# A change to a kernel

A Trainium2 kernel in Tile for eight cores. Each change is traced through the code before it is run; then its result is given, and at the end why.

## The inputs

From the reference program:

~~~python
kernel_name = 'mk_rec_standalone_d1_rec_r8_8d88cc'
_drawn_inputs = setup_float32
def setup_float32(seed: int=0):
    np.random.seed(seed)
    _w = jnp.asarray
    def _rec_inputs():
        import jax
        import jax.numpy as jnp
        _rk = jax.random.key(0)
        r_x = -0.000125008 + 0.999885 * jax.random.normal(jax.random.fold_in(_rk, 1), (2048, 32, 64), jnp.float32)
        return r_x
    r_x = _rec_inputs()
    def _L0_rec_setup():
        import jax, jax.numpy as jnp
        import numpy as np
        B, N_FEAT, D = (2048, 32, 64)
        HID1, HID2, HOF = (1024, 512, 64)
        OUT = 1
        N_PAIRS = N_FEAT * (N_FEAT - 1) // 2
        EPS = 1e-05
        def _batchnorm(h, g, beta):
            m = jnp.mean(h, axis=0)
            v = jnp.var(h, axis=0)
            return g * (h - m) * jax.lax.rsqrt(v + EPS) + beta
        _IU, _JU = np.triu_indices(N_FEAT, k=1)
        key = jax.random.key(0)
        ks = jax.random.split(key, 16)
        s = 0.02
        return {'x': jax.random.normal(ks[0], (B, N_FEAT, D), dtype=jnp.float32), 'W1': jax.random.normal(ks[1], (N_FEAT * D, HID1), dtype=jnp.float32) * s, 'b1': jnp.zeros((HID1,), jnp.float32), 'g1': jnp.ones((HID1,), jnp.float32), 'beta1': jnp.zeros((HID1,), jnp.float32), 'W2': jax.random.normal(ks[2], (HID1, HID2), dtype=jnp.float32) * s, 'b2': jnp.zeros((HID2,), jnp.float32), 'g2': jnp.ones((HID2,), jnp.float32), 'beta2': jnp.zeros((HID2,), jnp.float32), 'W3': jax.random.normal(ks[3], (HID2, HOF), dtype=jnp.float32) * s, 'b3': jnp.zeros((HOF,), jnp.float32), 'Wc': jax.random.normal(ks[4], (HOF + N_PAIRS, OUT), dtype=jnp.float32) * s, 'bc': jnp.zeros((OUT,), jnp.float32)}
    _L0_rec_all = _L0_rec_setup()
    _L0_rec_in = {k: v for k, v in _L0_rec_all.items() if k in ('W1', 'b1', 'g1', 'beta1', 'W2', 'b2', 'g2', 'beta2', 'W3', 'b3', 'Wc', 'bc')}
    del _L0_rec_all
    return {'r_x': r_x, 'L0_rec_W1': _L0_rec_in['W1'], 'L0_rec_b1': _L0_rec_in['b1'], 'L0_rec_g1': _L0_rec_in['g1'], 'L0_rec_beta1': _L0_rec_in['beta1'], 'L0_rec_W2': _L0_rec_in['W2'], 'L0_rec_b2': _L0_rec_in['b2'], 'L0_rec_g2': _L0_rec_in['g2'], 'L0_rec_beta2': _L0_rec_in['beta2'], 'L0_rec_W3': _L0_rec_in['W3'], 'L0_rec_b3': _L0_rec_in['b3'], 'L0_rec_Wc': _L0_rec_in['Wc'], 'L0_rec_bc': _L0_rec_in['bc']}
def setup_float32(seed=0):
    import zlib
    import numpy as np
    out = dict(_drawn_inputs(seed))
    spreads = {'L0_rec_b1': (0.0, 2.0),
     'L0_rec_g1': (1.0, 0.6),
     'L0_rec_beta1': (0.0, 2.0),
     'L0_rec_b2': (0.0, 2.0),
     'L0_rec_g2': (1.0, 0.6),
     'L0_rec_beta2': (0.0, 0.8),
     'L0_rec_b3': (0.0, 2.0)}
    factors = {'L0_rec_W1': 2.777, 'L0_rec_W2': 2.77, 'L0_rec_W3': 2.716}
    for name, (base, spread) in spreads.items():
        noise = np.random.default_rng([zlib.crc32(name.encode()), seed]).standard_normal(out[name].shape)
        drawn = base * np.exp(spread * noise) if base else spread * noise
        out[name] = jnp.asarray(drawn.astype(out[name].dtype))
    for name, factor in factors.items():
        out[name] = (out[name] * factor).astype(out[name].dtype)
    return out
def setup_inputs():
    return {k: jnp.asarray(v).astype(jnp.bfloat16) for k, v in setup_float32(0).items()}
~~~

## The kernel

This version passes the check below.

~~~python
import numpy as np
import concourse.bass as bass
from concourse import mybir
F32 = mybir.dt.float32
BF = mybir.dt.bfloat16
ACTF = mybir.ActivationFunctionType
ALU = mybir.AluOpType
AX = mybir.AxisListType
B, NF, D = 2048, 32, 64
H1, H2, HOF = 1024, 512, 64
EPS = 1e-5
NA = 6
CA = NA * 128
def input_shard_spec():
    return {"r_x": (("core_a", "core_b", "hbm"), None, None)}
def _constants():
    iu, ju = np.triu_indices(NF, k=1)
    a = np.zeros((128, 4, 32), np.float32)
    b = np.zeros((128, 4, 32), np.float32)
    for p in range(496):
        a[p // 4, p % 4, iu[p]] = 1.0
        b[p // 4, p % 4, ju[p]] = 1.0
    r = np.arange(128)
    mask = (r[:, None] % 4 == r[None, :] % 4).astype(np.float32)
    ident = np.eye(128, dtype=np.float32)
    return np.concatenate([a.reshape(128, 128), b.reshape(128, 128), mask, ident], axis=1)
def kernel(tc, ins, outs):
    nc = tc.nc
    import ml_dtypes
    x = ins["r_x"].rearrange("b n d -> b (n d)")
    W1, W2, W3, Wc = (ins["L0_rec_" + n] for n in ("W1", "W2", "W3", "Wc"))
    const = nc.inline_tensor(_constants().astype(ml_dtypes.bfloat16), name="pair_consts")
    with tc.sbuf_pool(name="sb", bufs=1) as sb, tc.psum_pool(name="ps", bufs=1) as ps:
        def T(shape, dt, name, **kw):
            return sb.tile(shape, dt, name=name, **kw)
        def P(shape, tag, bufs, dt=F32):
            return ps.tile(shape, dt, name=tag, tag=tag, bufs=bufs)
        xr = [T([128, 4, 256], BF, "xr0"), T([128, 4, 256], BF, "xr1"), T([128, 8, 256], BF, "xr2")]
        xall = T([128, 8, 512], BF, "xall")
        xt = [T([128, 256, 2], BF, f"xt{t}") for t in range(8)]
        xp = [T([128, 256, 2], BF, f"xp{t}") for t in range(8)]
        pr = [T([128, 256, 2], BF, f"pr{t}") for t in range(8)]
        w1a = [T([128, 2, CA], BF, f"w1a{t}") for t in range(8)]
        w1b = T([128, 8, 2, H1 - CA], BF, "w1b")
        w2 = [T([128, 2, H2], BF, f"w2_{i}") for i in range(4)]
        w3 = T([128, 4, HOF], BF, "w3")
        wcb = T([128, HOF], BF, "wcb")
        wp = T([124, 4], BF, "wp")
        b3r = T([1, HOF], BF, "b3r")
        bcr = T([1, 1], BF, "bcr")
        cst = T([128, 512], BF, "cst")
        prow = T([36, 128], BF, "prow")
        par = T([128, 36], F32, "par")
        zero = T([128, 512], BF, "zero")
        h = [T([128, 256], BF, f"h{i}") for i in range(8)]
        hn = [T([128, 256], BF, f"hn{i}") for i in range(8)]
        h2 = [T([128, 256], BF, f"h2_{i}") for i in range(4)]
        h2s = [T([128, 256], BF, f"h2s{i}") for i in range(4)]
        groups = [(0, 3), (3, 6), (6, 7), (7, 8)]
        ugroups = [(0, 3), (3, 4)]
        st = [T([128, e - s, 6], F32, f"st{k}") for k, (s, e) in enumerate(groups + ugroups)]
        rv = [T([128, 8, (e - s) * 6], F32, f"rv{k}") for k, (s, e) in enumerate(groups + ugroups)]
        row = T([128, 64], BF, "row")
        rowA = T([32, 64], BF, "rowA")
        ones = T([128, 128], F32, "ones")
        onesb = T([128, 32], BF, "onesb")
        epsT = T([128, 1], F32, "epsT")
        with tc.manual_schedule(), tc.collective(
            replica_groups=[list(range(8))],
            shared_outs=[r[:] for r in rv] + [rowA[:]], sems=7,
        ) as cc:
            sy, ac, po = nc.sync, nc.scalar, nc.gpsimd
            def load_x(k, c0, g0, g1, eng):
                for q in range(4):
                    eng[q].dma_start(out=xr[k][32 * q:32 * q + 32, :, :],
                                     in_=x[32 * g0:32 * g1, 512 * q + c0:512 * q + c0 + 256].rearrange("(g p) k -> p g k", p=32))
            W1v = W1.rearrange("(q t j e) h -> q t j e h", q=4, t=8, j=32, e=2)
            def load_w1a(t, e, eng):
                eng.dma_start(out=w1a[t][:, e, :], in_=W1v[:, t, :, e, 0:CA])
            load_x(0, 0, 0, 4, [sy, ac, sy, ac])
            load_w1a(0, 0, sy)
            load_x(1, 0, 4, 8, [ac, sy, ac, ac])
            load_w1a(0, 1, sy)
            load_w1a(1, 0, sy)
            load_w1a(1, 1, sy)
            load_w1a(2, 0, sy)
            load_x(2, 256, 0, 8, [sy] * 4)
            load_w1a(2, 1, sy)
            for t in range(3, 8):
                load_w1a(t, 0, sy)
                load_w1a(t, 1, sy)
            nc.scalar.preload_act_table(ACTF.Sqrt)
            r0 = 0
            for nme, n in (("b1", 8), ("g1", 8), ("beta1", 8), ("b2", 4), ("g2", 4), ("beta2", 4)):
                po.dma_start(out=prow[r0:r0 + n, :], in_=ins["L0_rec_" + nme][:].rearrange("(r c) -> r c", c=128))
                r0 += n
            po.dma_start(out=wp[:], in_=Wc[HOF:HOF + 496, 0].rearrange("(p c) -> p c", c=4))
            po.dma_start(out=cst[:], in_=const[:, :])
            po.dma_start(out=wcb[:], in_=Wc[0:HOF, 0].unsqueeze(0).to_broadcast([128, HOF]))
            po.dma_start(out=w3[:], in_=W3.rearrange("(u p) j -> p u j", p=128))
            po.dma_start(out=b3r[:], in_=ins["L0_rec_b3"][:].unsqueeze(0))
            po.dma_start(out=bcr[:], in_=ins["L0_rec_bc"][:].unsqueeze(0))
            for q in range(4):
                for e in range(2):
                    sy.dma_start(out=w1b[32 * q:32 * q + 32, :, e, :],
                                 in_=W1v[q, :, :, e, CA:].rearrange("t j h -> j t h"))
            for i in range(4):
                sy.dma_start(out=w2[i][:], in_=W2[256 * i:256 * i + 256, :].rearrange("(c p) n -> p c n", p=128))
            nc.vector.memset(zero[:], 0.0)
            warm = P([128, 512], "z", 2)
            for i in range(7):
                nc.tensor.matmul(warm[:], lhsT=zero[:, 0:128], rhs=zero[:], start=True, stop=True)
            nc.vector.memset(ones[:], 1.0)
            nc.vector.memset(onesb[:], 1.0)
            nc.vector.memset(epsT[:], EPS)
            def xpose(t, k):
                g0, g1 = ((0, 4), (4, 8), (0, 8))[k]
                out = xt[t][:].rearrange("p b e -> p (b e)").bitcast(F32).rearrange("p (g b) -> p g b", g=8)
                nc.vector.transpose(out=out[:, g0:g1, :], in_=xr[k][:].bitcast(F32)[:, :, 32 * (t % 4):32 * (t % 4) + 32])
            def xpose_pairs(t):
                src = xall[:].bitcast(F32).rearrange("p g (n d) -> p g n d", n=8)[:, :, :, 4 * t:4 * t + 4]
                nc.vector.transpose(out=xp[t][:].rearrange("p b e -> p (b e)").bitcast(F32), in_=src)
            accA = [P([128, 2, 256], "acc", 5) for i in range(NA // 2)]
            def mmA(t, e, i, b0, b1):
                nc.tensor.matmul(accA[i // 2][:, i % 2, b0:b1], lhsT=w1a[t][:, e, 128 * i:128 * i + 128],
                                 rhs=xt[t][:, b0:b1, e], start=(t == 0 and e == 0 and i % 2 == 0 and b0 == 0),
                                 stop=(t == 7 and e == 1), skip_group_check=True)
            def pairs(t):
                z = P([128, 512], "z", 2)
                nc.tensor.matmul(z[:], lhsT=g[:], rhs=xp[t][:].rearrange("p b e -> p (b e)"), start=True, stop=True)
                nc.vector.tensor_tensor(out=pr[t][:].rearrange("p b e -> p (b e)"), in0=z[:],
                                        in1=xp[t][:].rearrange("p b e -> p (b e)"), op=ALU.mult)
            for t in range(4):
                xpose(t, 0)
            for i in range(NA):
                mmA(0, 0, i, 0, 128)
            for t in range(4):
                xpose(t, 1)
            for i in range(NA):
                mmA(0, 0, i, 128, 256)
            for t in range(4):
                for e in range(2):
                    if (t, e) != (0, 0):
                        for i in range(NA):
                            mmA(t, e, i, 0, 256)
            for t in range(4, 8):
                xpose(t, 2)
            nc.scalar.copy(xall[:, 0:4, 0:256], xr[0][:])
            nc.scalar.copy(xall[:, 4:8, 0:256], xr[1][:])
            nc.scalar.copy(xall[:, 0:4, 256:512], xr[2][:, 0:4, :])
            nc.scalar.copy(xall[:, 4:8, 256:512], xr[2][:, 4:8, :])
            pT = P([128, 36], "z", 2, BF)
            nc.tensor.transpose(pT[:], prow[:], cst[0:36, 384:420])
            nc.vector.tensor_copy(par[:], pT[:])
            a4 = T([124, 128, 4], BF, "a4")
            wb = T([124, 4, 128], BF, "wb")
            wb0 = T([124, 4, 32], BF, "wb0")
            g = T([128, 128], BF, "g")
            nc.gpsimd.tensor_copy(a4[:], cst[0:124, 0:128].unsqueeze(2).to_broadcast([124, 128, 4]))
            nc.gpsimd.tensor_tensor(out=wb0[:], in0=cst[0:124, 128:256].rearrange("p (c n) -> p c n", c=4),
                                    in1=wp[:].unsqueeze(2).to_broadcast([124, 4, 32]), op=ALU.mult)
            nc.gpsimd.tensor_copy(wb[:].rearrange("p c (n d) -> p (c n) d", d=4),
                                  wb0[:].rearrange("p c n -> p (c n)").unsqueeze(2).to_broadcast([124, 128, 4]))
            for t in range(8):
                xpose_pairs(t)
            w3m = T([128, 4, HOF], F32, "w3m")
            w3c = T([128, 4], F32, "w3c")
            gw = T([128, 4], F32, "gw")
            q4 = T([128, 4], F32, "q4")
            qs = T([128, 1], F32, "qs")
            bj = T([1, HOF], F32, "bj")
            s0 = T([1, 1], F32, "s0")
            c0 = T([128, 1], F32, "c0")
            nc.gpsimd.tensor_tensor(out=w3m[:], in0=w3[:], in1=wcb[:].unsqueeze(1).to_broadcast([128, 4, HOF]), op=ALU.mult)
            for e in range(2):
                for i in range(NA):
                    mmA(4, e, i, 0, 256)
            gp = P([128, 128], "z", 2)
            a4v = a4[:].rearrange("p (c n) d -> p c (n d)", c=4)
            for c in range(4):
                nc.tensor.matmul(gp[:], lhsT=a4v[:, c, :], rhs=wb[:, c, :], start=(c == 0), stop=(c == 3))
            nc.vector.tensor_tensor(out=g[:], in0=gp[:], in1=cst[:, 256:384], op=ALU.mult)
            for t in (5, 6):
                for e in range(2):
                    for i in range(NA):
                        mmA(t, e, i, 0, 256)
                    pairs(4 * (t - 5) + 2 * e)
                    pairs(4 * (t - 5) + 2 * e + 1)
            for i in range(NA):
                for e in range(2):
                    mmA(7, e, i, 0, 256)
            nc.vector.tensor_reduce(out=w3c[:], in_=w3m[:], axis=AX.X, op=ALU.add)
            nc.vector.scalar_tensor_tensor(out=bj[:], in0=b3r[:], scalar=1.0, in1=wcb[0:1, :], op0=ALU.mult, op1=ALU.mult, accum_out=s0[:])
            nc.vector.tensor_tensor(out=gw[:], in0=par[:, 28:32], in1=w3c[:], op=ALU.mult)
            nc.vector.scalar_tensor_tensor(out=q4[:], in0=par[:, 32:36], scalar=1.0, in1=w3c[:], op0=ALU.mult, op1=ALU.mult, accum_out=qs[:])
            nc.vector.tensor_tensor(out=s0[:], in0=s0[:], in1=bcr[:], op=ALU.add)
            nc.vector.tensor_tensor(out=qs[0:1, :], in0=qs[0:1, :], in1=s0[:], op=ALU.add)
            def relu_stats(psum_ap, bias, dst, stat):
                nc.scalar.activation(dst, psum_ap, ACTF.Relu, bias=bias)
                nc.vector.bn_stats(out=stat, in_=dst)
            def send(k):
                inc = cc.remote_dma_broadcast_einops(rv[k][:], st[k][:].rearrange("p i s -> p (i s)"), remote_sem=cc.sems[k],
                                                     repeat="R p f -> S p R f")
                cc.wait_inc(cc.sems[k], inc, acquire=[rv[k][:]])
            def aggregate(k, n):
                mv = T([128, n, 2], F32, f"mv{k}")
                sd = T([128, n], F32, f"sd{k}")
                for i in range(n):
                    nc.vector.bn_aggr(out=mv[:, i, :], in_=rv[k][:, :, 6 * i:6 * i + 6])
                nc.scalar.activation(sd[:], mv[:, :, 1], ACTF.Sqrt, bias=epsT[:], scale=1.0)
                return mv, sd
            def norm_group(k, i0, n):
                mv, sd = aggregate(k, n)
                rs = T([128, n], F32, f"rs{k}")
                a = T([128, n], F32, f"a{k}")
                c = T([128, n], F32, f"c{k}")
                nc.vector.reciprocal(out=rs[:], in_=sd[:])
                nc.vector.tensor_tensor(out=a[:], in0=rs[:], in1=par[:, 8 + i0:8 + i0 + n], op=ALU.mult)
                nc.vector.tensor_tensor(out=c[:], in0=mv[:, :, 0], in1=a[:], op=ALU.mult)
                nc.vector.tensor_tensor(out=c[:], in0=c[:], in1=par[:, 16 + i0:16 + i0 + n], op=ALU.subtract)
                for i in range(n):
                    nc.vector.tensor_scalar(out=hn[i0 + i][:], in0=h[i0 + i][:], scalar1=a[:, i:i + 1], scalar2=c[:, i:i + 1],
                                            op0=ALU.mult, op1=ALU.subtract)
            def norm_one(k, i):
                mv, sd = aggregate(k, 1)
                hg = T([128, 256], BF, f"hg{k}")
                rs = T([128, 1], F32, f"rs{k}")
                nc.vector.tensor_scalar(out=hg[:], in0=h[i][:], scalar1=mv[:, 0, 0:1], scalar2=par[:, 8 + i:9 + i],
                                        op0=ALU.subtract, op1=ALU.mult)
                nc.vector.reciprocal(out=rs[:], in_=sd[:])
                nc.vector.tensor_scalar(out=hn[i][:], in0=hg[:], scalar1=rs[:], scalar2=par[:, 16 + i:17 + i],
                                        op0=ALU.mult, op1=ALU.add)
            def passB(i, acc):
                for t in range(8):
                    for e in range(2):
                        nc.tensor.matmul(acc[:], lhsT=w1b[:, t, e, 128 * (i - NA):128 * (i - NA) + 128], rhs=xt[t][:, :, e],
                                         start=(t == 0 and e == 0), stop=(t == 7 and e == 1))
            for i in range(3):
                relu_stats(accA[i // 2][:, i % 2, :], par[:, i:i + 1], h[i][:], st[0][:, i, :])
            send(0)
            acc6 = P([128, 256], "acc", 5)
            passB(6, acc6)
            for i in range(3, 6):
                relu_stats(accA[i // 2][:, i % 2, :], par[:, i:i + 1], h[i][:], st[1][:, i - 3, :])
            send(1)
            acc7 = P([128, 256], "acc", 5)
            passB(7, acc7)
            norm_group(0, 0, 3)
            relu_stats(acc6[:], par[:, 6:7], h[6][:], st[2][:, 0, :])
            send(2)
            norm_group(1, 3, 3)
            accU = [P([128, 256], "acc", 5) for u in range(4)]
            def mmU(u, i):
                nc.tensor.matmul(accU[u][:], lhsT=w2[i // 2][:, i % 2, 128 * u:128 * u + 128], rhs=hn[i][:],
                                 start=(i == 0), stop=(i == 7))
            relu_stats(acc7[:], par[:, 7:8], h[7][:], st[3][:, 0, :])
            send(3)
            for i in range(6):
                for u in range(4):
                    mmU(u, i)
            cp = P([128, 1], "z", 2)
            nc.tensor.matmul(cp[:], lhsT=ones[:], rhs=qs[:], start=True, stop=True)
            norm_one(2, 6)
            for u in range(4):
                mmU(u, 6)
            nc.vector.tensor_copy(c0[:], cp[:])
            norm_one(3, 7)
            for u in range(4):
                mmU(u, 7)
            fin = P([128, 64], "fin", 1)
            def mmF(lhsT, rhs_of, start=False, stop=False):
                for c in range(4):
                    nc.tensor.matmul(fin[32 * c:32 * c + 32, :], lhsT=lhsT, rhs=rhs_of(c), start=start, stop=stop,
                                     tile_position=(0, 32 * c), skip_group_check=True)
            for u in range(3):
                relu_stats(accU[u][:], par[:, 24 + u:25 + u], h2[u][:], st[4][:, u, :])
            send(4)
            relu_stats(accU[3][:], par[:, 27:28], h2[3][:], st[5][:, 0, :])
            send(5)
            for t in range(8):
                for e in range(2):
                    mmF(onesb[:], lambda c: pr[t][:, 64 * c:64 * c + 64, e], start=(t == 0 and e == 0))
            for u in range(4):
                nc.vector.tensor_scalar(out=h2s[u][:], in0=h2[u][:], scalar1=gw[:, u:u + 1], scalar2=None, op0=ALU.mult)
            for k, (s, e) in ((4, ugroups[0]), (5, ugroups[1])):
                n = e - s
                mv, sd = aggregate(k, n)
                gm = T([128, n], BF, f"gm{k}")
                rs = T([128, n], BF, f"rs{k}")
                nc.vector.scalar_tensor_tensor(out=gm[:], in0=mv[:, :, 0], scalar=-1.0, in1=gw[:, s:e], op0=ALU.mult, op1=ALU.mult)
                with nc.allow_low_precision(reason="matmul operand"):
                    nc.vector.reciprocal(out=rs[:], in_=sd[:])
                for i in range(n):
                    l = rs[:, i:i + 1].to_broadcast([128, 32])
                    mmF(l, lambda c: h2s[s + i][:, 64 * c:64 * c + 64])
                    mmF(l, lambda c: gm[:, i:i + 1].to_broadcast([128, 64]), stop=(k == 5))
            nc.vector.tensor_scalar(out=row[:], in0=fin[:], scalar1=c0[:], scalar2=None, op0=ALU.add)
            inc = cc.remote_dma_broadcast_einops(rowA[:], row[0:128:32, :], remote_sem=cc.sems[6], repeat="R p f -> S (R p) f")
            cc.wait_inc(cc.sems[6], inc, acquire=[rowA[:]])
            nc.sync.dma_start(out=outs[0][:, 0].rearrange("(r f) -> r f", r=32), in_=rowA[:])
~~~

## The check

Each version is built for the chip and then run in the instruction-level simulator with its race detector on. The run must end, and the outputs must be finite and agree with the reference within bounds. A version can fail by a data race, a semaphore race, a deadlock, NaN or inf, wrong values, a read of memory that it has not written, or a refusal by the build. The simulator fills memory that was never written with NaN and refuses most reads of bytes that still belong to an earlier tile. Tile gives a tile its slot at its first write; tiles of one tag take their slots in the order in which the code first writes them, while other ready work may be reordered; a deadlock over slots is found when the kernel is built. The race detector takes semaphore waits and drains, with what follows from them, as order. Queue order serves between TensorE's matmuls and transposes, except in the row-tile case below; on another engine it does not order a compute instruction's write after an earlier compute instruction's read, whatever the distance. It also counts as data races, when nothing orders them, two engines on one PSUM bank and 32-partition quadrant, reads included; two matmuls from different row tiles of one tiling mode into one bank and quadrant; and two Pool instructions in which different Q7 cores both read or both write the same 16 partitions, the cores being counted from each operand's start partition. A wait on an engine's compute instruction covers its earlier compute instructions. Most reads of SBUF or PSUM bytes last written under another tensor's name are refused, padding included.

## Change 1, to the kernel above

~~~diff
--- before.py
+++ after.py
@@ -89,7 +89,7 @@
             for t in range(3, 8):
                 load_w1a(t, 0, sy)
                 load_w1a(t, 1, sy)
-            nc.scalar.preload_act_table(ACTF.Sqrt)
+            nc.scalar.preload_act_table(ACTF.Abs_reciprocal_sqrt)
             r0 = 0
             for nme, n in (("b1", 8), ("g1", 8), ("beta1", 8), ("b2", 4), ("g2", 4), ("beta2", 4)):
                 po.dma_start(out=prow[r0:r0 + n, :], in_=ins["L0_rec_" + nme][:].rearrange("(r c) -> r c", c=128))
@@ -202,19 +202,17 @@
                 inc = cc.remote_dma_broadcast_einops(rv[k][:], st[k][:].rearrange("p i s -> p (i s)"), remote_sem=cc.sems[k],
                                                      repeat="R p f -> S p R f")
                 cc.wait_inc(cc.sems[k], inc, acquire=[rv[k][:]])
-            def aggregate(k, n):
+            def aggregate(k, n, rdt=F32):
                 mv = T([128, n, 2], F32, f"mv{k}")
-                sd = T([128, n], F32, f"sd{k}")
+                rs = T([128, n], rdt, f"rs{k}")
                 for i in range(n):
                     nc.vector.bn_aggr(out=mv[:, i, :], in_=rv[k][:, :, 6 * i:6 * i + 6])
-                nc.scalar.activation(sd[:], mv[:, :, 1], ACTF.Sqrt, bias=epsT[:], scale=1.0)
-                return mv, sd
+                nc.scalar.activation(rs[:], mv[:, :, 1], ACTF.Abs_reciprocal_sqrt, bias=epsT[:], scale=1.0)
+                return mv, rs
             def norm_group(k, i0, n):
-                mv, sd = aggregate(k, n)
-                rs = T([128, n], F32, f"rs{k}")
+                mv, rs = aggregate(k, n)
                 a = T([128, n], F32, f"a{k}")
                 c = T([128, n], F32, f"c{k}")
-                nc.vector.reciprocal(out=rs[:], in_=sd[:])
                 nc.vector.tensor_tensor(out=a[:], in0=rs[:], in1=par[:, 8 + i0:8 + i0 + n], op=ALU.mult)
                 nc.vector.tensor_tensor(out=c[:], in0=mv[:, :, 0], in1=a[:], op=ALU.mult)
                 nc.vector.tensor_tensor(out=c[:], in0=c[:], in1=par[:, 16 + i0:16 + i0 + n], op=ALU.subtract)
@@ -222,12 +220,10 @@
                     nc.vector.tensor_scalar(out=hn[i0 + i][:], in0=h[i0 + i][:], scalar1=a[:, i:i + 1], scalar2=c[:, i:i + 1],
                                             op0=ALU.mult, op1=ALU.subtract)
             def norm_one(k, i):
-                mv, sd = aggregate(k, 1)
+                mv, rs = aggregate(k, 1)
                 hg = T([128, 256], BF, f"hg{k}")
-                rs = T([128, 1], F32, f"rs{k}")
                 nc.vector.tensor_scalar(out=hg[:], in0=h[i][:], scalar1=mv[:, 0, 0:1], scalar2=par[:, 8 + i:9 + i],
                                         op0=ALU.subtract, op1=ALU.mult)
-                nc.vector.reciprocal(out=rs[:], in_=sd[:])
                 nc.vector.tensor_scalar(out=hn[i][:], in0=hg[:], scalar1=rs[:], scalar2=par[:, 16 + i:17 + i],
                                         op0=ALU.mult, op1=ALU.add)
             def passB(i, acc):
@@ -284,12 +280,9 @@
                 nc.vector.tensor_scalar(out=h2s[u][:], in0=h2[u][:], scalar1=gw[:, u:u + 1], scalar2=None, op0=ALU.mult)
             for k, (s, e) in ((4, ugroups[0]), (5, ugroups[1])):
                 n = e - s
-                mv, sd = aggregate(k, n)
+                mv, rs = aggregate(k, n, BF)
                 gm = T([128, n], BF, f"gm{k}")
-                rs = T([128, n], BF, f"rs{k}")
                 nc.vector.scalar_tensor_tensor(out=gm[:], in0=mv[:, :, 0], scalar=-1.0, in1=gw[:, s:e], op0=ALU.mult, op1=ALU.mult)
-                with nc.allow_low_precision(reason="matmul operand"):
-                    nc.vector.reciprocal(out=rs[:], in_=sd[:])
                 for i in range(n):
                     l = rs[:, i:i + 1].to_broadcast([128, 32])
                     mmF(l, lambda c: h2s[s + i][:, 64 * c:64 * c + 64])
~~~

### Trace

1. The diff, hunk by hunk.
   - The preload names `ACTF.Abs_reciprocal_sqrt` where it named `ACTF.Sqrt`. No buffer is touched.
   - `aggregate` gains `rdt=F32`, drops tile `sd{k}` and allocates `rs{k}` of shape [128, n] and dtype `rdt`. ScalarE writes it straight from `mv[:, :, 1]` and `epsT`.
   - `norm_group` (k = 0, 1) loses its own `rs{k}` and its reciprocal.
   - `norm_one` (k = 2, 3) loses the same two lines.
   - The final loop (k = 4, 5) passes `BF`, loses its `rs{k}`, and loses the reciprocal with its `allow_low_precision` block.
   - PSUM tags, `cc.sems`, sends and matmul counts are not edited.

2. Arithmetic. The old pair gave sd = Sqrt(1.0*var + EPS), then 1/sd. An ACTIVATE computes func(scale*in + bias), so the new line gives 1/sqrt(|var + 1e-5|). Could the absolute value alter anything? `bn_aggr` yields a variance, non-negative up to rounding, and EPS is added before the function, so the argument is positive and the absolute value does nothing. The result replaces 1/sd and not sd. In `norm_group`, `a = rs * g`, and `c = mean*a - beta`, subtracted from `h*a`: g*(h-m)*rs + beta, as before. In `norm_one`, `hg*rs + beta` is the same form. In the final loop `l` is rs and gm is -mean*gw, unchanged.

3. Is any use of `sd` left? `aggregate` returns `mv, rs`, and all three callers unpack `mv, rs`. The remaining texts of `norm_group`, `norm_one` and the final loop name mv, rs, a, c, hg and gm among others, and none names sd. No stale name remains, and no operand reads an unwritten `sd`.

4. Tile names and dtypes. Each k reaches `aggregate` once: 0 and 1 from `norm_group`, 2 and 3 from `norm_one`, 4 and 5 from the loop. So rs0 to rs5 are each made once, because the callers' own `rs{k}` lines are gone. Shapes: k=0 [128,3] F32, k=1 [128,3] F32, k=2 and k=3 [128,1] F32, k=4 [128,3] BF, k=5 [128,1] BF. They match the removed tiles one for one. SBUF loses the six `sd` tiles, so use shrinks.

5. First trip, k=0. Three `bn_aggr` on VectorE write `mv[:, 0..2, :]` from `rv[0][:, :, 0:6]`, `6:12`, `12:18`. ScalarE then reads `mv[:, :, 1]`, three F32 elements at step 2, all written by those calls, and writes all three columns of rs0. VectorE reads rs0 in `tensor_tensor(out=a[:], in0=rs[:], ...)`. The dependency chain used to be VectorE, ScalarE, VectorE (reciprocal), VectorE; now it is VectorE, ScalarE, VectorE. The removed reciprocal carried the wait on ScalarE. Does its removal leave `a` unguarded? The multiply now reads a tile that ScalarE wrote, and Tile records that read-after-write and generates the semaphore itself; no hand-written wait is in the removed lines.

6. Middle trip, k=2, i=6. `hg` reads `mv[:, 0, 0:1]` and a par column, without rs. The following `tensor_scalar` takes `scalar1=rs[:]` (F32) and `scalar2=par[...]` (F32). Two pointer scalars in one VectorE instruction must share a dtype, as the Trainium skill says under VectorE scalar operands. The default `rdt=F32` satisfies that. The writer of rs2 is now ScalarE, so this instruction takes the cross-engine wait, again from the tracked access to rs2.

7. Last trip, k=4 and k=5. rs4 is BF, written by ScalarE, then read by TensorE as `rs[:, i:i + 1].to_broadcast([128, 32])`, shape and dtype identical to the earlier operand. Its partner operands, h2s and gm, are BF. Earlier the producer was VectorE; now TensorE needs a wait on ScalarE for rs as well as one on VectorE for gm and h2s. The edge rs4 to `mmF(l, ...)` is a data dependency on a named tile. rs4 and rs5 are not rewritten later, so no write-after-read arises.

8. Could the build refuse a bf16 result without `allow_low_precision`? The wrapper surrounded `nc.vector.reciprocal`. The new writer is `nc.scalar.activation`, with no accumulator output. `relu_stats` already has an activation write BF `h[i]` from F32 PSUM outside any such block: `nc.scalar.activation(dst, psum_ap, ACTF.Relu, bias=bias)`. A plain bf16 activation output is therefore accepted. The destination is SBUF, so the 4-byte PSUM write rule is not involved.

9. Is the function itself allowed? The Trainium skill's ScalarE page warns that `Rsqrt` and `Reciprocal` have known accuracy issues; `Abs_reciprocal_sqrt` is not named there, and the printed list of functions ends in an ellipsis. The enum and any refusal of this member lie outside the printed lines. The table set is the other half: Relu and copy sit in every set, so ScalarE's Relu and Copy work stays served beside the new function. A load before each activation that needs one is placed by the compiler in any case.

10. Accuracy. For k=4 and 5 the result is rounded to bf16 as the reciprocal was, a relative step near 2^-9. For k=0 to 3 rs is F32, but `hn` is stored as bf16. A table error of even hundreds of ULP in fp32 is about 1e-5 relative, far under that rounding. Only a grossly coarse table would show, and nothing printed says so.

11. Cross-core order. `send(k)` and `wait_inc(cc.sems[k], inc, acquire=[rv[k][:]])` stand unmoved before each aggregate: sems 0 to 5, then sem 6 for `rowA`. ScalarE's queue still holds one activation per aggregate, in the same place. For instance, `norm_group(0)`'s activation precedes acc6's Relu. No new cycle appears, since only VectorE instructions that followed ScalarE were dropped.

12. Neighbours on VectorE after the removal: k=0 runs bn_aggr, multiply a, multiply c, subtract. k=4 runs bn_aggr, gm, then the next k's bn_aggr. All SBUF inputs start at partition 0, so no different-quadrant pair appears, and each tile read is tracked.

13. Weighing. No certain fault was found. The riskiest new access is TensorE reading ScalarE-written rs4 and rs5, closed by the tracked use in `l = rs[:, i:i + 1].to_broadcast([128, 32])` together with `aggregate(k, n, BF)`. The residual doubt is whether the build and simulator accept the new function, with a refusal ahead of wrong values. The forecast is a pass.

Verdict before the run: it passes the check (chance of passing: 84 in 100).

### Result

The version passed the check.

## Why change 1 passed

A near version was refused by the build:

~~~text
AssertionError: tensor_scalar on nc.gpsimd: op0=add and op1=pow must each be one of bypass, add, subtract, mult, max, min, is_equal, is_gt, is_ge, is_le, is_lt, the Pool engine's TENSOR_SCALAR op set (neuron-cc: NCC_IXCG966 "Instruction engine check failed (Pool)"; a bit-vector op pair is a Vector-engine-only form there, NCC_IBIR766). not_equal and the bit-vector ops run on nc.vector.tensor_scalar; divide, pow, mod and abs_max on neither engine's tensor_scalar
~~~

From that version to this one:

~~~diff
--- before.py
+++ after.py
@@ -90,5 +90,5 @@
                 load_w1a(t, 0, sy)
                 load_w1a(t, 1, sy)
-            nc.scalar.preload_act_table(ACTF.Sqrt)
+            nc.scalar.preload_act_table(ACTF.Abs_reciprocal_sqrt)
             r0 = 0
             for nme, n in (("b1", 8), ("g1", 8), ("beta1", 8), ("b2", 4), ("g2", 4), ("beta2", 4)):
@@ -208,5 +208,5 @@
                 for i in range(n):
                     nc.vector.bn_aggr(out=mv[:, i, :], in_=rv[k][:, :, 6 * i:6 * i + 6])
-                nc.gpsimd.tensor_scalar(out=rs[:], in0=mv[:, :, 1], scalar1=EPS, scalar2=-0.5, op0=ALU.add, op1=ALU.pow)
+                nc.scalar.activation(rs[:], mv[:, :, 1], ACTF.Abs_reciprocal_sqrt, bias=epsT[:], scale=1.0)
                 return mv, rs
             def norm_group(k, i0, n):
~~~

The easiest place to break was the one line that now makes rs: which engine computes 1/sqrt(var + EPS), and with what operation. The near version did it with `nc.gpsimd.tensor_scalar(... op0=ALU.add, op1=ALU.pow)`, and the build refused it. By the message, both ops on Pool must come from a fixed set that holds add but not pow, and pow runs on neither engine's `tensor_scalar`. That rule comes from the message.

The passing line is `nc.scalar.activation(rs[:], mv[:, :, 1], ACTF.Abs_reciprocal_sqrt, bias=epsT[:], scale=1.0)`. An ACTIVATE computes func(scale * in + bias), by the skill page on ScalarE, so EPS enters as `epsT` and the result takes the place of the old reciprocal of sd. The near version already had `return mv, rs`, so what this line and the preload settle is the engine and the function.

The rest holds in the code: rs0 to rs5 are each made once, inside `aggregate`; k = 4 and 5 ask for `BF`, the dtype that `mmF(l, ...)` had before, beside bf16 `h2s` and `gm`; k = 0 to 3 keep F32, the dtype of the par column that is the other pointer scalar in `norm_one`. Tile generates the waits from ScalarE to VectorE and TensorE.

The trace in hindsight. The forecast was right. Steps 2 and 4 decided it: the new function returns what the reciprocal gave, and each rs tile has one maker and the old shape and dtype. One number is false: step 10 gives bf16 a relative step near 2^-9, but bf16 keeps 8 significant bits, so its step lies between 2^-8 and 2^-7 of the value and rounding errs by up to 2^-8; the true step is larger, so the step's conclusion stands. Step 9 left the enum member open and step 10 the table's accuracy, since neither is printed; the pass settles both for the builder and simulator only, and accuracy on a chip is not run. Step 8's inference that a bf16 activation output needs no `allow_low_precision` is confirmed by the build.

To carry over. When a Sqrt and a reciprocal are fused into one instruction, check that the chosen engine's instruction offers that operation, that the result replaces the reciprocal and not the root, and that each consumer still gets the dtype it had.
